# A change to a kernel

A Trainium2 kernel in raw Bass. Each change is traced through the code before it is run; then its result is given, and at the end why.

## The inputs

The reference program's inputs, by name, type and shape:

~~~text
x: float32 [128, 128, 256]
ctx_1024: float32 [128, 128, 256]
mask_1x1xSxS2_ik1: int32 [1, 1, 128, 128]
L0_attn_Wq: float32 [256, 256]
L0_attn_bq: float32 [256]
L0_attn_Wk: float32 [256, 256]
L0_attn_bk: float32 [256]
L0_attn_Wv: float32 [256, 256]
L0_attn_bv: float32 [256]
L0_attn_Wo: float32 [256, 256]
L0_attn_bo: float32 [256]
L0_xattn_wq_w: float32 [256, 256]
L0_xattn_wq_b: float32 [256]
L0_xattn_wk_w: float32 [256, 256]
L0_xattn_wk_b: float32 [256]
L0_xattn_wv_w: float32 [256, 256]
L0_xattn_wv_b: float32 [256]
L0_xattn_wo_w: float32 [256, 256]
L0_xattn_wo_b: float32 [256]
L0_ffn_W_fc: float32 [1024, 256]
L0_ffn_ln_w: float32 [1024]
L0_ffn_ln_b: float32 [1024]
L0_ffn_W_proj: float32 [256, 1024]
~~~

## The kernel

This version passes the check below. Parts that the changes do not touch are left out, as marked.

~~~python
from contextlib import ExitStack
import concourse.bass as bass
from concourse import mybir
F32, F16, BF16, I32 = mybir.dt.float32, mybir.dt.float16, mybir.dt.bfloat16, mybir.dt.int32
ALU = mybir.AluOpType
ACT = mybir.ActivationFunctionType
AX = mybir.AxisListType
P = 128
B, S, D = 128, 128, 256
H = 16
HD = D // H
F = 1024
G = 4
NG = B // G
T = G * S
KT = D // P
FT = F // P
PAIRS = H // 2
HALF = 64
# ... lines 20 to 23 left out
BLOCKS = S // VW
WS = 8.0
# ... lines 26 to 28 left out
GAMMA_EPS = 1e-6
MASKED = 1e-9
NEG = -1e30
HI, LO = 0, 1
# ... lines 33 to 39 stand in the diff
    def __init__(self, x, ctx, mask, sWq, sbq, sWk, sbk, sWv, sbv, sWo, sbo,
                 xWq, xbq, xWk, xbk, xWv, xbv, xWo, xbo, Wfc, lnw, lnb, Wp):
# ... lines 42 to 45 left out
        self.Wfc, self.lnw, self.lnb, self.Wp = Wfc, lnw, lnb, Wp
# ... lines 47 to 54 stand in the diff
        self.s2B = sb("s2B", [P, D])
        self.c2B = sb("c2B", [P, D])
        self.ident = sb("ident", [P, P])
# ... lines 58 to 69 left out
def allocators(nc, stack, program):
    sb = lambda name, shape, dt=F32: stack.enter_context(nc.sbuf_tensor(name, shape, dt))
    ps = lambda name, shape, dt=F32: stack.enter_context(nc.psum_tensor(name, shape, dt))
    sem = lambda name: program.enter_context(nc.semaphore(name))
    return sb, ps, sem
def wait(engine, sem, count):
    if not isinstance(count, int) or count > 0:
        engine.wait_ge(sem, count)
# ... lines 78 to 100 stand in the diff
            mlp.unrolled(sp, lambda i: mlp.sync(sp, i))
            mlp.await_stores(sp)
# ... lines 103 to 111 stand in the diff
        @block.scalar
        def _(act):
# ... lines 114 to 123 stand in the diff
        @block.vector
        def _(dve):
# ... lines 126 to 170 stand in the diff
        ones = sb("ones", [P, P])
        asum = sb("asum", [P, 2])
        thr = sb("thr", [P, 2])
        nthr = sb("nthr", [P, 2])
        cntW = sb("cntW", [P, 1])
        imask = sb("imask", [P, S], I32)
# ... lines 177 to 208 stand in the diff
                act.dma_start(bcol[:, n], b.rearrange("(m p) -> p m", p=P), allow_slow_non_contiguous=True).then_inc(bias_in, 16)
            for n, b in enumerate(ins.v_biases):
# ... lines 211 to 217 stand in the diff
                nc.gpsimd.memset(t[:, :], 0.0).then_inc(zeroed, 1)
# ... lines 219 to 223 left out
            nc.gpsimd.memset(ones[:, :], 1.0).then_inc(zeroed, 1)
# ... lines 225 to 228 left out
            for r in range(2):
                if r:
                    pool.wait_ge(consts, 3)
                nc.gpsimd.affine_select(out=sh.sel[:, :, :], in_=sh.sel[:, :, :], compare_op=ALU.not_equal, fill=SHIFT,
                                        base=-(HALF * r + STEP - 1), pattern=[[-2 * STEP, FT // 2], [-STEP * FT, KT]],
                                        channel_multiplier=1).then_inc(consts, 1)
        def turn_weights(pe):
            pe.wait_ge(consts, 2)
# ... lines 237 to 243 stand in the diff
                elif n == 7:
                    pe.wait_ge(bv_split, 2)
                pe.wait_ge(w_in[n], 16)
                for mt in range(KT):
                    for kt in range(KT):
# ... lines 249 to 259 stand in the diff
            for n, w in enumerate(ORDER):
                act.wait_ge(w_T, n + 1)
                nc.scalar.activation(WT[:, w, HI], bank[:, TURN[n], :].rearrange("p (k o) -> p k o", k=KT),
                                     ACT.Copy, scale=WS).then_inc(w_hi, 1)
            act.wait_ge(w_lo, 1)
        def mask_parts(dve):
            dve.wait_ge(mask_in, 16)
# ... lines 267 to 272 left out
            for n in range(2):
                half = slice(HALF * n, HALF * (n + 1))
                nc.vector.tensor_copy(maskc2[:, n], maskc[:, half].unsqueeze(1).broadcast_to([P, 2, HALF]))
                nc.vector.tensor_copy(ident2[:, n], ident[:, half].unsqueeze(1).broadcast_to([P, 2, HALF])).then_inc(dup_done, 1)
# ... lines 277 to 280 left out
        def weights_low(dve):
# ... lines 282 to 288 stand in the diff
                    for o in range(2):
# ... lines 290 to 293 left out
                        last.then_inc(order_done, 1)
                if n == 6:
# ... lines 296 to 298 left out
                    last.then_inc(bv_split, 1)
                    dve.wait_ge(bv_split, 1)
                    for c in range(2 * KT):
                        last = nc.vector.tensor_tensor(bvB[:, LO, c], bank[:, TURN[7], c:c + 1].broadcast_to([P, P]), bvB[:, HI, c], ALU.subtract)
                    last.then_inc(bv_split, 1)
                dve.wait_ge(w_hi, n + 1)
# ... lines 305 to 312 stand in the diff
                half = slice(HALF * n, HALF * (n + 1))
                for h in range(2):
                    nc.vector.tensor_copy(pick[half, h, HALF * h:HALF * (h + 1)], ident[half, half])
            dve.wait_ge(cnt_done, 1)
            nc.vector.tensor_scalar(mfloor[:, :], cntW[:, :], 0.0, NEG, ALU.is_le, ALU.mult).then_inc(cnt_done, 1)
            for jq in range(4):
                for block in range(BLOCKS):
                    nc.vector.tensor_scalar(cntL[VW * jq:VW * (jq + 1), block:block + 1], cntW[VW * block:VW * (block + 1), :], WS, None,
# ... lines 321 to 326 stand in the diff
                for h in range(2):
# ... lines 328 to 351 stand in the diff
            nc.tensor.transpose(bank[:, 5, 0:S], maskc[:, :], ident[:, :])
            for n, (rows, cols) in enumerate(((ident2, maskc), (maskc2, ident))):
                for h in range(2):
                    at = (2 * n + h) * S
                    last = nc.tensor.matmul(bank[:, 4, at:at + S], rows[:, h].rearrange("p a c -> p (a c)"), cols[:, :], start=True, stop=True)
# ... lines 357 to 425 stand in the diff
    def __init__(self, cross, g, n):
        self.cross, self.g, self.n, self.k = cross, g, n, n // 2
        self.wq, self.wk, self.wv, self.wo = range(4 if cross else 0, 8 if cross else 4)
        self.which = 1 if cross else 0
# ... lines 430 to 432 left out
        self.src = sb(n + "_src", [P, G, D])
# ... lines 434 to 439 left out
        self.xb = sb(n + "_xb", [P, 2, G, D])
# ... lines 441 to 445 left out
        self.loaded = sem(n + "_loaded")
        self.stats_done = sem(n + "_stats_done")
        self.moments = sem(n + "_moments")
        self.var_ready = sem(n + "_var_ready")
        self.rstd_ready = sem(n + "_rstd_ready")
        self.nmean_ready = sem(n + "_nmean_ready")
        self.nmr_ready = sem(n + "_nmr_ready")
        self.xn_ready = sem(n + "_xn_ready")
        self.xb_ready = sem(n + "_xb_ready")
# ... lines 455 to 459 left out
        self.qk_lo = sem(n + "_qk_lo")
# ... lines 461 to 482 left out
def attention(nc, program, ins, sh, x1_dram, x2_dram, prep):
    x_groups = ins.x.rearrange("(n b) s d -> n s b d", b=G)
# ... lines 485 to 493 left out
    with ExitStack() as stack:
        sb, ps, sem = allocators(nc, stack, program)
# ... lines 496 to 501 stand in the diff
        odd_stk = sb("odd_stk", [P, 2, 2, FT // 2, KT, T], F16)
        even.stk, odd.stk = even_stk, odd_stk
        att = sb("att", [P, KT, T])
# ... lines 505 to 516 stand in the diff
        pbank = ps("product_bank", [P, 2, 512])
# ... lines 518 to 524 left out
        def stored_by(job):
            return stored if job.cross else x1_stored
# ... lines 527 to 532 stand in the diff
        def slots(program, first, last):
            for n in range(first, last):
                program(Slot(n))
        def stacked_by(count):
            return 16 * (STACK_DMAS * count + min(count, 2))
        def stack_rows(sp, ch, job, block):
            ring = job.k % 2
            parts, done, count = ((slice(1, 3), ch.qk_hi, 4), (slice(0, 3, 2), ch.qk_lo, 2), (slice(1, 4, 2), ch.qk_lo, 4))[block]
            sp.wait_ge(done, 4 * job.k + count)
            for j in range(FT // 2):
                rows = slice(2 * HD * j, 2 * HD * (j + 1))
                sp.dma_start(ch.stk[block::STEP, ring, :, j], qk[rows, parts]).then_inc(ch.stacked, 16)
            if block == 0:
# ... lines 546 to 552 stand in the diff
                             transpose=True).then_inc(done, 16)
# ... lines 554 to 569 left out
            def load():
                if s.load:
                    source = (x1_groups if s.load.cross else x_groups)[s.load.g]
                    if s.load.cross:
                        sp.wait_ge(x1_stored, 16 * (s.load.g + 1))
                    wait(sp, a.xb_ready, s.load.k)
                    sp.dma_start(a.src[:, :, :], source).then_inc(a.loaded, 16)
# ... lines 577 to 586 left out
            def maxima():
                if s.max:
                    sp.wait_ge(a.mT_out, s.max.k + 1)
                    sp.dma_start(a.stk[STEP - 1::2 * STEP, s.max.k % 2, 0].rearrange("p j k t -> p (j k) t"),
                                 a.negmT[:, :].unsqueeze(1).broadcast_to([H, FT, T])).then_inc(a.m_in, 16)
            turn_context()
            stacks(0)
            stacks(1)
# ... lines 595 to 603 stand in the diff
                pool.wait_ge(hi_ready, count)
                nc.gpsimd.tensor_tensor(out, src, hi, ALU.subtract).then_inc(lo_ready, 1)
# ... lines 606 to 611 left out
            def low_norm():
                if s.norm:
                    low(xs[:, LO], xn[:, :, :], xs[:, HI], a.xs_hi, a.xs_lo, s.norm.k + 1)
            def residual():
# ... lines 616 to 627 stand in the diff
                    nc.gpsimd.tensor_tensor(a.xb[:, s.norm.k % 2], a.src[:, :, :], bias, ALU.add).then_inc(a.xb_ready, 1)
            def deviations():
                if s.mom:
                    pool.wait_ge(b.moments, s.mom.k + 1)
                    nc.gpsimd.tensor_tensor(b.ve[:, :], b.mv[:, :, 1], sh.eps[:, :], ALU.add).then_inc(b.var_ready, 1)
                    nc.gpsimd.tensor_tensor(b.nmean[:, :], b.mv[:, :, 0], sh.mone[:, :].broadcast_to([P, G]), ALU.mult).then_inc(b.nmean_ready, 1)
                    pool.wait_ge(b.var_ready, s.mom.k + 1)
                    wait(pool, b.xn_ready, s.mom.k)
                    nc.gpsimd.tensor_tensor(b.rstd[:, :], b.ve[:, :], sh.mhalf[:, :], ALU.pow).then_inc(b.rstd_ready, 1)
                    pool.wait_ge(b.nmean_ready, s.mom.k + 1)
                    pool.wait_ge(b.rstd_ready, s.mom.k + 1)
                    nc.gpsimd.tensor_tensor(b.nmr[:, :], b.nmean[:, :], b.rstd[:, :], ALU.mult).then_inc(b.nmr_ready, 1)
            low_context()
# ... lines 641 to 647 stand in the diff
            act = nc.scalar
# ... lines 649 to 652 left out
            def tile(n):
                if s.proj:
# ... lines 655 to 657 left out
                    act.activation(qk[:, 1 + n // 2, n % 2], pbank[:, n % 2], ACT.Identity,
                                   bias=sh.bcol[:, 2 * s.proj.which + n // 2, n % 2:n % 2 + 1]).then_inc(b.qk_hi, 1)
# ... lines 660 to 736 left out
            values_out(1)
# ... lines 738 to 746 stand in the diff
                    g, eight = divmod(m, 2)
                    dve.tensor_reduce(a.mx[:, g * H:(g + 1) * H].rearrange("p (r e j) -> p r e j", r=2, e=2)[:, :, eight],
                                      sbank[:, :, :].rearrange("p r (j k) -> p r j k", j=4), AX.X, ALU.max).then_inc(a.max_done, 1)
            def tile(n):
                if s.proj:
                    dve.wait_ge(b.qk_hi, 4 * s.proj.k + n + 1)
# ... lines 753 to 767 left out
            def outputs(ch, job, qd):
# ... lines 769 to 789 left out
                kt, side = divmod(qd, 2)
                to = att[:, kt].rearrange("p (b t c) -> p b t c", b=G, t=BLOCKS)[:, :, :, HD * side:HD * (side + 1)]
# ... lines 792 to 796 left out
            def negate():
                if s.max:
                    dve.wait_ge(a.max_done, 8 * s.max.k + 8)
                    if s.max.cross:
                        dve.scalar_tensor_tensor(a.negm[:, :], a.mx[:, :], sh.mfloor[:, :], sh.mshift[:, :].broadcast_to([P, G * H]), ALU.max, ALU.mult).then_inc(a.negm_ready, 1)
                    else:
                        dve.tensor_tensor(a.negm[:, :], a.mx[:, :], sh.mshift[:, :].broadcast_to([P, G * H]), ALU.mult).then_inc(a.negm_ready, 1)
            def masked_arguments():
# ... lines 805 to 822 stand in the diff
            else:
                masked_values()
                outputs(a, s.out, 3)
# ... lines 826 to 851 stand in the diff
                for h in range(2):
# ... lines 853 to 906 left out
            def tile(n):
                if s.proj is None:
                    return
                k = s.proj.k
# ... lines 911 to 917 stand in the diff
                    elif s.max:
                        pe.wait_ge(a.qk_lo, 4 * s.max.k + 4)
                else:
                    pe.wait_ge(b.qk_lo, 4 * k + n - 1)
                if n == 2 and s.proj.cross:
                    pe.wait_ge(c_turned, 16 * (s.proj.g + 1))
# ... lines 924 to 991 left out
            tile(3)
# ... lines 993 to 998 stand in the diff
            products(0, 1)
# ... lines 1000 to 1013 left out
            masked_values()
# ... lines 1015 to 1020 stand in the diff
            sp.wait_ge(primed, count)
        def prime_queries(dve, ch, ring, consts):
            dve.wait_ge(consts, 4)
            dve.tensor_copy(ch.stk[:, ring, 1], sh.sel[:, :, :].unsqueeze(3).broadcast_to([P, FT // 2, KT, T])).then_inc(primed, 1)
        def prime_values(dve, ch):
# ... lines 1026 to 1037 stand in the diff
    STEPS = 2 * G
    TURN_BANK = (0, 1, 2, 0, 1, 2, 0, 1)
    with ExitStack() as stack:
        sb, ps, sem = allocators(nc, stack, program)
        src = sb("ffn_src", [P, 2, G, D])
# ... lines 1043 to 1056 left out
        hnmr = sb("hnmr", [P, G])
# ... lines 1058 to 1068 stand in the diff
        xhi_ready, xlo_ready, x_turned = sem("ffn_xhi_ready"), sem("ffn_xlo_ready"), sem("ffn_x_turned")
# ... lines 1070 to 1163 left out
        def dve_body(i):
# ... lines 1165 to 1172 left out
            for half in range(2):
                k = 2 * i + half
                n, q, f = k + 1, k - 1, k - 2
                for s in range(STEPS):
# ... lines 1177 to 1206 left out
                    if s > 3 and here(n + 1):
                        if s == 4:
                            dve.wait_ge(loaded[half], 16 * ((n + 1) // 2 + 1) if isinstance(n, int) else 16 * (i + 2))
                        dve.bn_stats(stats[:, s - 4], src[:, half, s - 4]).then_inc(stats_done, 1)
        def pe_body(i):
            pe = nc.tensor
            def second(q, t):
                pe.wait_ge(glo_ready, 8 * q + t + 1)
                for b in range(G):
# ... lines 1216 to 1222 stand in the diff
            for half in range(2):
                k = 2 * i + half
                n, q, f = k + 1, k - 1, k - 2
                for s in range(STEPS):
                    if here(q):
                        if s == 0:
                            pe.wait_ge(hid_ready, 8 * (q + 1))
                        wait(pe, glo_ready, 8 * q + s - (2 if s > 2 else (5 if s == 2 else 1)))
# ... lines 1231 to 1233 left out
                    if s == 0 and here(f):
                        second(f, FT - 1)
# ... lines 1236 to 1246 stand in the diff
                        for t in ((), (), (0,), (1,), (2,), (3,), (4,), (5, 6))[s]:
                            second(q, t)
        def load_first(sp):
# ... lines 1250 to 1255 stand in the diff
            for i in range(1, NG // 2 + 1):
# ... lines 1257 to 1260 left out
        part = Program()
        part.steps, part.unrolled, part.load_first, part.await_stores = steps, unrolled, load_first, await_stores
        part.sync, part.gpsimd, part.scalar, part.vector, part.tensor = sp_body, pool_body, act_body, dve_body, pe_body
# ... lines 1264 to 1282 left out
~~~

## The check

Each version is built for the chip and then run in the instruction-level simulator with its race detector on. The run must end, and the outputs must be finite and agree with the reference within bounds. A version can fail by a data race, a semaphore race, a deadlock, NaN or inf, wrong values, a read of memory that it has not written, or a refusal by the build. The simulator fills memory that was never written with NaN and refuses most reads of bytes that still belong to an earlier tile.

## Change 1, to the kernel above

~~~diff
--- before.py
+++ after.py
@@ -33,7 +33,8 @@
 SPLITS = ((HI, HI), (LO, HI), (HI, LO))
 SQ, SK, SV, SO, XQ, XK, XV, XO = range(8)
 STACK_DMAS = 3 * FT // 2 + 1
-PREPARED = 29600
+PREPARED = 33775
+PREPARED_LATE = 528
 LEAD = 6
 CTX_RINGS = 3
 class Inputs:
@@ -47,8 +48,6 @@
 class Shared:
     def __init__(self, sb):
         self.WT = sb("WT", [P, 8, 2, KT, D], F16)
-        self.wfcT = sb("wfcT", [P, KT, F], F16)
-        self.wpT = sb("wpT", [P, FT, D], F16)
         self.bcol = sb("bcol", [P, 4, KT])
         self.boB = sb("boB", [P, 2, D])
         self.lnwc = sb("lnwc", [P, FT])
@@ -78,23 +77,32 @@
 def decoder_layer_kernel(nc, ins, out):
     x1_dram = nc.dram_tensor("x1_scratch", (B, S, D), F32, kind="Internal").ap()
     x2_dram = nc.dram_tensor("x2_scratch", (B, S, D), F32, kind="Internal").ap()
+    wfc_dram = nc.dram_tensor("wfc_scratch", (P, KT * F), F16, kind="Internal").ap()
+    wp_dram = nc.dram_tensor("wp_scratch", (P, FT * D), F16, kind="Internal").ap()
     with ExitStack() as stack, nc.Block() as block:
         sb, _, _ = allocators(nc, stack, stack)
         sh = Shared(sb)
-        prep = setup(nc, stack, ins, sh)
+        prep = setup(nc, stack, ins, sh, wfc_dram, wp_dram)
         att = attention(nc, stack, ins, sh, x1_dram, x2_dram, prep)
-        mlp = ffn(nc, stack, sh, x2_dram, out, att)
+        mlp = ffn(nc, stack, sh, x2_dram, out, att, wfc_dram, wp_dram)
         LAST = 2 * NG
         @block.sync
         def _(sp):
             att.load_first(sp)
-            prep.load_weights(sp)
-            att.slots(lambda s: att.sync(sp, s), -3, -1)
+            prep.load_weights(sp, 0, 2)
+            att.slots(lambda s: att.sync(sp, s), -3, -2)
+            prep.load_weights(sp, 2, 8)
+            att.slots(lambda s: att.sync(sp, s, loads=False), -2, -1)
+            prep.load_ffn(sp)
             att.await_primed(sp, 1)
-            att.slots(lambda s: att.sync(sp, s), -1, 0)
+            att.slots(lambda s: att.sync(sp, s, loads=False), -1, 0)
+            att.load_second(sp)
             att.await_primed(sp, 8)
+            att.slots(lambda s: att.sync(sp, s, prep.turn_made), 0, 1)
+            att.slots(lambda s: att.sync(sp, s), 1, 2)
+            prep.store_made(sp)
             att.load_context(sp)
-            att.slots(lambda s: att.sync(sp, s), 0, LAST)
+            att.slots(lambda s: att.sync(sp, s), 2, LAST)
             mlp.load_first(sp)
             mlp.sync(sp, -1)
             att.slots(lambda s: att.sync(sp, s), LAST, LAST + 2)
@@ -103,9 +111,8 @@
         @block.gpsimd
         def _(pool):
             prep.constants(pool)
-            att.slots(lambda s: att.gpsimd(pool, s), -3, -2)
-            att.slots(lambda s: att.gpsimd(pool, s, prep.bo_done), -2, -1)
-            att.slots(lambda s: att.gpsimd(pool, s), -1, LAST)
+            att.slots(lambda s: att.gpsimd(pool, s, prep.bo_done), -3, 0)
+            att.slots(lambda s: att.gpsimd(pool, s), 0, LAST)
             mlp.gpsimd(-1)
             att.slots(lambda s: att.gpsimd(pool, s), LAST, LAST + 2)
             mlp.steps(pool, mlp.gpsimd)
@@ -114,10 +121,11 @@
             prep.load_small(act)
             att.slots(att.scalar, -3, -1)
             prep.weights_high(act)
+            att.slots(att.scalar, -1, 0)
             prep.magnitudes(act)
-            att.slots(att.scalar, -1, 0)
+            att.slots(att.scalar, 0, 1)
             prep.projection_out(act)
-            att.slots(att.scalar, 0, LAST)
+            att.slots(att.scalar, 1, LAST)
             mlp.scalar(-1)
             att.slots(att.scalar, LAST, LAST + 2)
             mlp.steps(act, mlp.scalar)
@@ -126,45 +134,45 @@
             att.prime_queries(dve, att.even, 0, prep.consts)
             att.slots(att.vector, -3, -2)
             prep.mask_parts(dve)
+            att.prime_queries(dve, att.odd, 0, prep.consts)
             att.slots(att.vector, -2, -1)
             prep.weights_low(dve)
-            prep.ternary(dve)
-            att.slots(att.vector, -1, 0)
+            att.slots(lambda s: att.vector(s, late=True), -1, 0)
+            prep.bias_out(dve)
+            prep.mask_out(dve)
+            att.prime_values(dve, att.even)
+            att.prime_queries(dve, att.even, 1, prep.consts)
+            att.prime_values(dve, att.odd)
+            att.prime_queries(dve, att.odd, 1, prep.consts)
+            att.slots(lambda s: att.vector(s, prep.ternary, first=True), 0, 1)
+            att.slots(lambda s: att.vector(s, prep.tables_out), 1, 2)
             prep.mask_tables(dve)
-            prep.tables(dve)
-            prep.ternary_out(dve)
-            prep.tables_out(dve)
-            att.prime_values(dve, att.even)
-            att.prime_queries(dve, att.odd, 0, prep.consts)
-            att.prime_queries(dve, att.even, 1, prep.consts)
-            att.prime_queries(dve, att.odd, 1, prep.consts)
-            att.prime_values(dve, att.odd)
-            att.slots(att.vector, 0, LAST)
+            att.slots(att.vector, 2, LAST)
             mlp.vector(-1)
             att.slots(att.vector, LAST, LAST + 2)
             mlp.steps(dve, mlp.vector)
         @block.tensor
         def _(pe):
             prep.turn_weights(pe)
+            att.slots(att.tensor, -3, 0)
+            prep.bias_products(pe)
+            prep.mask_products(pe)
             prep.total(pe)
-            att.slots(att.tensor, -3, 0)
-            prep.mask_products(pe)
-            prep.turn_ternary(pe, att.even.qk_lo)
-            prep.table_products(pe)
-            prep.await_tables(pe)
-            att.slots(att.tensor, 0, LAST + 2)
+            att.slots(att.tensor, 0, 1)
+            prep.await_masks(pe)
+            att.slots(lambda s: att.tensor(s, prep.table_products), 1, 2)
+            att.slots(att.tensor, 2, LAST + 2)
             mlp.steps(pe, mlp.tensor)
 class Program:
     pass
-def setup(nc, program, ins, sh):
-    WT, wfcT, wpT, bcol, boB, c2B, s2B = sh.WT, sh.wfcT, sh.wpT, sh.bcol, sh.boB, sh.c2B, sh.s2B
+def setup(nc, program, ins, sh, wfc_dram, wp_dram):
+    WT, bcol, boB, c2B, s2B = sh.WT, sh.bcol, sh.boB, sh.c2B, sh.s2B
     ident, ident16, pick, mhalf = sh.ident, sh.ident16, sh.pick, sh.mhalf
     maskB, maskBT, maskcT, cntL, mfloor = sh.maskB, sh.maskBT, sh.maskcT, sh.cntL, sh.mfloor
     with ExitStack() as stack:
         sb, ps, sem = allocators(nc, stack, program)
         held = sb("held_for_attention", [P, PREPARED])
         fnat = sb("fnat", [P, 2, F * KT])
-        neg = sb("neg", [P, F * KT])
         lnb_col = sb("lnb_col", [P, FT])
         bv_col = sb("bv_col", [P, 2 * KT])
         bvB = sb("bvB", [P, 2, 2 * KT, P], F16)
@@ -177,32 +185,48 @@
         maskc = sb("maskc", [P, S])
         maskc2 = sb("maskc2", [P, 2, 2, HALF])
         ident2 = sb("ident2", [P, 2, 2, HALF])
+        identO = sb("identO", [P, P])
+        held_late = sb("held_for_outputs", [P, PREPARED_LATE])
         wnat = sb("wnat", [P, 8, KT, D])
-        wout = sb("wout", [P, 2, KT, D])
-        wpT32 = wnat[:, 0:4].rearrange("p w k d -> p (w k) d")
+        wpT = sb("wpT_made", [P, FT, D], F16)
+        neg = sb("neg", [P, F * KT])
+        tern = wnat[:, 0:4].rearrange("p w k d -> p (w k d)").bitcast(F16).rearrange("p (n e) -> p n e", n=2)
         lnB = wnat[:, 4:6].rearrange("p w k (a c) -> p (w k a) c", c=P)
-        identO = sb("identO", [P, P])
+        wfcT = wnat[:, 6:8].rearrange("p w k d -> p (w k d)").bitcast(F16)
+        wout = neg[:, 0:2 * KT * D].rearrange("p (n k d) -> p n k d", n=2, k=KT)
+        wpT32 = neg[:, :].rearrange("p (t d) -> p t d", t=FT)
         bank = ps("setup_bank", [P, 8, 512])
         w_in = [sem("w_in%d" % n) for n in range(8)]
-        f_in, bias_in, lnb_in, lnw_in, mask_in = sem("f_in"), sem("bias_in"), sem("lnb_in"), sem("lnw_in"), sem("mask_in")
+        f_in, bias_in, mask_in = sem("f_in"), sem("bias_in"), sem("mask_in")
         zeroed, consts = sem("zeroed"), sem("consts")
         w_T, w_hi, w_lo = sem("w_T"), sem("w_hi"), sem("w_lo")
-        abs_done, total_done, gamma_done, thr_done = sem("abs_done"), sem("total_done"), sem("gamma_done"), sem("thr_done")
+        abs_done, total_done, thr_done = sem("abs_done"), sem("total_done"), sem("thr_done")
         neg_done, tern_done = sem("neg_done"), sem("tern_done")
-        fc_T, fc_out, pj_T, pj_out = sem("fc_T"), sem("fc_out"), sem("pj_T"), sem("pj_out")
+        made_turned, pj_out = sem("made_turned"), sem("pj_out")
         lnb_done, c2_mm, c2_done = sem("lnb_done"), sem("c2_mm"), sem("c2_done")
         dup_done, m_mm, m_out = sem("dup_done"), sem("m_mm"), sem("m_out")
         m_done, cnt_done = sem("m_done"), sem("cnt_done")
-        bv_turned, order_done, bv_split, bo_mm, bo_done = sem("bv_turned"), sem("order_done"), sem("bv_split"), sem("bo_mm"), sem("bo_done")
+        made_stored, bv_turned, order_done, bv_split, bo_mm, bo_done = sem("made_stored"), sem("bv_turned"), sem("order_done"), sem("bv_split"), sem("bo_mm"), sem("bo_done")
         ORDER = (SQ, SK, SV, XQ, XK, XV, SO, XO)
         TURN = (6, 7, 0, 1, 2, 3, 4, 5)
-        PROJECTION = (6, 0)
-        def load_weights(sp):
-            for n, w in enumerate(ORDER):
+        def load_weights(sp, first, last):
+            for n in range(first, last):
+                w = ORDER[n]
                 sp.dma_start(wnat[:, w], ins.weights[w].rearrange("(m p) i -> p m i", p=P)).then_inc(w_in[n], 16)
+        def load_ffn(sp):
             sp.dma_start(fnat[:, 0], ins.Wfc.rearrange("(t p) d -> p t d", p=P)).then_inc(f_in, 16)
             sp.dma_start(fnat[:, 1], ins.Wp.rearrange("(t p) h -> p t h", p=P)).then_inc(f_in, 16)
-            sp.dma_start(lnb_col[:, :], ins.lnb.rearrange("(t p) -> p t", p=P), allow_slow_non_contiguous=True).then_inc(lnb_in, 16)
+            sp.dma_start(lnb_col[:, :], ins.lnb.rearrange("(t p) -> p t", p=P), allow_slow_non_contiguous=True).then_inc(f_in, 16)
+        def turn_made(sp):
+            sp.wait_ge(tern_done, 1)
+            sp.dma_start(wfcT.rearrange("p (a s) -> p a s", s=P), tern[:, 0], transpose=True).then_inc(made_turned, 16)
+            sp.wait_ge(tern_done, 2)
+            sp.dma_start(wpT[:, :, :].rearrange("p t (m s) -> p (t m) s", s=P), tern[:, 1], transpose=True).then_inc(made_turned, 16)
+        def store_made(sp):
+            sp.wait_ge(made_turned, 32)
+            sp.dma_start(wfc_dram, wfcT).then_inc(made_stored, 16)
+            sp.dma_start(wp_dram, wpT[:, :, :].rearrange("p t d -> p (t d)")).then_inc(made_stored, 16)
+            sp.wait_ge(made_stored, 32)
         def load_small(act):
             act.dma_start(imask[:, :], ins.mask[0, 0]).then_inc(mask_in, 16)
             for n, b in enumerate(ins.qk_biases):
@@ -211,7 +235,7 @@
                 act.dma_start(bv_col[:, n * KT:(n + 1) * KT], b.rearrange("(m p) -> p m", p=P), allow_slow_non_contiguous=True).then_inc(bias_in, 16)
             for n in range(2):
                 act.dma_start(boB[:, n], ins.o_biases[n].partition_broadcast(P)).then_inc(bias_in, 16)
-            act.dma_start(sh.lnwc[:, :], ins.lnw.rearrange("(t p) -> p t", p=P), allow_slow_non_contiguous=True).then_inc(lnw_in, 16)
+            act.dma_start(sh.lnwc[:, :], ins.lnw.rearrange("(t p) -> p t", p=P), allow_slow_non_contiguous=True).then_inc(bias_in, 16)
         def constants(pool):
             nc.gpsimd.memset(sh.sel[:, :, :], 0.0).then_inc(zeroed, 1)
             for t in (ident, ident16):
@@ -237,7 +261,7 @@
             for n, w in enumerate(ORDER):
                 if n == 4:
                     pe.wait_ge(order_done, 1)
-                    pe.wait_ge(bias_in, 16 * 8)
+                    pe.wait_ge(bias_in, 16 * 9)
                     nc.tensor.matmul(bank[:, TURN[7], 0:2 * KT], identO[:, :], bv_col[:, :], start=True, stop=True).then_inc(bv_turned, 1)
                 elif n == 6:
                     pe.wait_ge(order_done, 3)
@@ -249,11 +273,12 @@
                         features = wout[:, n - 6, mt, kt * P:(kt + 1) * P] if n > 5 else wnat[:, w, mt, kt * P:(kt + 1) * P]
                         last = nc.tensor.transpose(bank[:, TURN[n], kt * D + mt * P:kt * D + (mt + 1) * P], features, ident[:, :])
                 last.then_inc(w_T, 1)
+        def bias_products(pe):
             pe.wait_ge(w_lo, 8)
             for n, wo in enumerate((SO, XO)):
                 for m, (a, wp) in enumerate(SPLITS):
                     for kt in range(KT):
-                        last = nc.tensor.matmul(bank[:, 0, n * D:(n + 1) * D], bvB[:, a, n * KT + kt], WT[:, wo, wp, kt],
+                        last = nc.tensor.matmul(bank[:, 3, n * D:(n + 1) * D], bvB[:, a, n * KT + kt], WT[:, wo, wp, kt],
                                                 start=(m == 0 and kt == 0), stop=(m == 2 and kt == KT - 1))
             last.then_inc(bo_mm, 1)
         def weights_high(act):
@@ -282,7 +307,7 @@
             for side in range(2):
                 last = nc.vector.tensor_copy(by_quads(identO[:, :], side), by_heads(ident[:, :], side))
             last.then_inc(order_done, 1)
-            dve.wait_ge(bias_in, 16 * 8)
+            dve.wait_ge(bias_in, 16 * 9)
             nc.vector.tensor_scalar(bcol[:, :, :], bcol[:, :, :], WS, None, ALU.mult)
             for n, w in enumerate(ORDER):
                 if n == 4:
@@ -305,8 +330,9 @@
                 nc.vector.scalar_tensor_tensor(WT[:, w, LO].rearrange("p k o -> p (k o)"), bank[:, TURN[n], :], WS,
                                                WT[:, w, HI].rearrange("p k o -> p (k o)"),
                                                ALU.mult, ALU.subtract).then_inc(w_lo, 1)
+        def bias_out(dve):
             dve.wait_ge(bo_mm, 1)
-            nc.vector.scalar_tensor_tensor(boB[:, :, :].rearrange("p n d -> p (n d)"), bank[:, 0, :], 1.0 / WS,
+            nc.vector.scalar_tensor_tensor(boB[:, :, :].rearrange("p n d -> p (n d)"), bank[:, 3, :], 1.0 / WS,
                                            boB[:, :, :].rearrange("p n d -> p (n d)"), ALU.mult, ALU.add).then_inc(bo_done, 1)
         def mask_tables(dve):
             for n in range(2):
@@ -321,6 +347,7 @@
                                             ALU.mult).then_inc(cnt_done, 1)
             dve.wait_ge(cnt_done, 2)
             nc.vector.tensor_scalar(mfloor[:, :], mfloor[:, :], MASKED * HD ** 0.5 * SHIFT, None, ALU.add).then_inc(cnt_done, 1)
+        def mask_out(dve):
             dve.wait_ge(m_mm, 1)
             nc.vector.tensor_copy(maskcT[:, :], bank[:, 5, 0:S])
             for n, to in enumerate((maskB, maskBT)):
@@ -328,24 +355,30 @@
                     at = (2 * n + h) * S
                     last = nc.vector.tensor_scalar(to[:, h], bank[:, 4, at:at + S], NEG, None, ALU.mult)
             last.then_inc(m_out, 1)
-        def ternary(dve):
-            dve.wait_ge(total_done, 1)
-            nc.vector.tensor_scalar(thr[:, :], bank[:, 0, 0:2], 1.0 / (F * D), GAMMA_EPS, ALU.mult, ALU.add).then_inc(gamma_done, 1)
-            dve.wait_ge(gamma_done, 1)
-            nc.vector.tensor_scalar(nthr[:, :], thr[:, :], -0.5, None, ALU.mult).then_inc(thr_done, 1)
-            dve.wait_ge(thr_done, 1)
-            nc.vector.tensor_scalar(thr[:, :], thr[:, :], 0.5, None, ALU.mult).then_inc(thr_done, 1)
-            dve.wait_ge(thr_done, 2)
-            for n in range(2):
+        def ternary(dve, m):
+            by_t, by_k = "p (t k c) -> p k t c", "p (k t c) -> p k t c"
+            if m == 1:
+                dve.wait_ge(total_done, 1)
+                nc.vector.tensor_scalar(thr[:, :], bank[:, 2, 0:2], 1.0 / (F * D), GAMMA_EPS, ALU.mult, ALU.add).then_inc(thr_done, 1)
+                dve.wait_ge(thr_done, 1)
+                nc.vector.tensor_scalar(nthr[:, :], thr[:, :], -0.5, None, ALU.mult).then_inc(thr_done, 1)
+                dve.wait_ge(thr_done, 2)
+                nc.vector.tensor_scalar(thr[:, :], thr[:, :], 0.5, None, ALU.mult).then_inc(thr_done, 1)
+                dve.wait_ge(thr_done, 3)
+            if m in (1, 3):
+                n = m // 2
                 wait(dve, tern_done, n)
                 nc.vector.tensor_scalar(neg[:, :], fnat[:, n], nthr[:, n:n + 1], None, ALU.is_lt).then_inc(neg_done, 1)
+            if m in (2, 4):
+                n = m // 2 - 1
+                natural, turned = ((by_t, by_k), (by_k, by_t))[n]
+                to, src, low = tern[:, n].rearrange(turned, k=KT, t=FT), fnat[:, n].rearrange(natural, k=KT, t=FT), neg[:, :].rearrange(natural, k=KT, t=FT)
                 dve.wait_ge(neg_done, n + 1)
-                nc.vector.scalar_tensor_tensor(fnat[:, n], fnat[:, n], thr[:, n:n + 1], neg[:, :],
-                                               ALU.is_gt, ALU.subtract).then_inc(tern_done, 1)
-        def ternary_out(dve):
-            for kt in range(KT):
-                dve.wait_ge(fc_T, kt + 1)
-                nc.vector.tensor_copy(wfcT[:, kt].rearrange("p (a h) -> p a h", a=2), bank[:, 2 * kt:2 * kt + 2, :]).then_inc(fc_out, 1)
+                for k in range(KT):
+                    last = nc.vector.scalar_tensor_tensor(to[:, k], src[:, k], thr[:, n:n + 1], low[:, k], ALU.is_gt, ALU.subtract)
+                last.then_inc(tern_done, 1)
+            if m == 6:
+                tables(dve)
         def mask_products(pe):
             pe.wait_ge(w_lo, 8)
             pe.wait_ge(dup_done, 2)
@@ -357,69 +390,46 @@
             last.then_inc(m_mm, 1)
         def total(pe):
             pe.wait_ge(abs_done, 2)
-            pe.wait_ge(bo_done, 1)
-            nc.tensor.matmul(bank[:, 0, 0:2], ones[:, :], asum[:, :], start=True, stop=True).then_inc(total_done, 1)
-        def turn_ternary(pe, tiles_out):
-            fc = fnat[:, 0].rearrange("p (t d) -> p t d", t=FT)
-            pj = fnat[:, 1].rearrange("p (t h) -> p t h", t=KT)
-            pe.wait_ge(tern_done, 2)
-            for kt in range(KT):
-                for t in range(FT):
-                    last = nc.tensor.transpose(bank[:, 2 * kt + t // 4, (t % 4) * P:(t % 4 + 1) * P],
-                                               fc[:, t, kt * P:(kt + 1) * P], ident[:, :])
-                last.then_inc(fc_T, 1)
-            for half in range(2):
-                if half:
-                    pe.wait_ge(fc_out, 1)
-                else:
-                    pe.wait_ge(tiles_out, 4)
-                for t in range(4 * half, 4 * half + 4):
-                    for m in range(KT):
-                        o = (t % 2) * D + m * P
-                        last = nc.tensor.transpose(bank[:, PROJECTION[half] + t // 2 % 2, o:o + P], pj[:, m, t * P:(t + 1) * P], ident[:, :])
-                last.then_inc(pj_T, 1)
+            nc.tensor.matmul(bank[:, 2, 0:2], ones[:, :], asum[:, :], start=True, stop=True).then_inc(total_done, 1)
         def magnitudes(act):
-            act.wait_ge(f_in, 32)
+            act.wait_ge(f_in, 48)
             for n in range(2):
                 wait(act, abs_done, n)
                 nc.scalar.activation(neg[:, :], fnat[:, n], ACT.Abs, accum_out=asum[:, n:n + 1]).then_inc(abs_done, 1)
         def projection_out(act):
-            for to in (wpT32, wpT):
-                for half in range(2):
-                    act.wait_ge(pj_T, half + 1)
-                    nc.scalar.activation(to[:, 4 * half:4 * half + 4, :].rearrange("p (a t) d -> p a (t d)", a=2),
-                                         bank[:, PROJECTION[half]:PROJECTION[half] + 2, :], ACT.Copy).then_inc(pj_out, 1)
+            act.wait_ge(made_turned, 32)
+            act.wait_ge(tern_done, 2)
+            nc.scalar.activation(wpT32[:, :, :], wpT[:, :, :], ACT.Copy).then_inc(pj_out, 1)
         def tables(dve):
-            dve.wait_ge(lnb_in, 16)
-            dve.wait_ge(lnw_in, 16)
+            dve.wait_ge(f_in, 48)
+            dve.wait_ge(bias_in, 16 * 9)
             for t in range(FT):
                 nc.vector.tensor_copy(lnB[:, t, 0:HALF], lnb_col[:, t:t + 1].broadcast_to([P, HALF]))
                 last = nc.vector.tensor_copy(lnB[:, t, HALF:P], sh.lnwc[:, t:t + 1].broadcast_to([P, HALF]))
             last.then_inc(lnb_done, 1)
-        def tables_out(dve):
+        def tables_out(dve, m):
+            if m != 2:
+                return
             dve.wait_ge(c2_mm, 1)
             for n, to in enumerate((c2B, s2B)):
                 for half in range(2):
-                    last = nc.vector.tensor_copy(to[HALF * half:HALF * (half + 1), :], bank[HALF * n:HALF * (n + 1), 2, 0:D])
+                    last = nc.vector.tensor_copy(to[HALF * half:HALF * (half + 1), :], bank[HALF * n:HALF * (n + 1), 5, 0:D])
             last.then_inc(c2_done, 1)
         def table_products(pe):
             pe.wait_ge(lnb_done, 1)
-            pe.wait_ge(fc_out, 2)
+            pe.wait_ge(pj_out, 1)
             for t in range(FT):
-                if t % 4 == 0:
-                    pe.wait_ge(pj_out, t // 4 + 1)
-                last = nc.tensor.matmul(bank[:, 2, 0:D], lnB[:, t], wpT32[:, t], start=(t == 0), stop=(t == FT - 1))
+                last = nc.tensor.matmul(bank[:, 5, 0:D], lnB[:, t], wpT32[:, t], start=(t == 0), stop=(t == FT - 1))
             last.then_inc(c2_mm, 1)
-        def await_tables(pe):
+        def await_masks(pe):
             pe.wait_ge(m_out, 1)
-            pe.wait_ge(pj_out, 4)
-            pe.wait_ge(c2_done, 1)
         prep = Program()
-        prep.load_weights, prep.load_small, prep.constants = load_weights, load_small, constants
+        prep.load_weights, prep.load_ffn, prep.load_small, prep.constants = load_weights, load_ffn, load_small, constants
+        prep.turn_made, prep.store_made = turn_made, store_made
         prep.turn_weights, prep.weights_high, prep.weights_low, prep.mask_parts = turn_weights, weights_high, weights_low, mask_parts
-        prep.mask_products, prep.turn_ternary, prep.ternary, prep.ternary_out = mask_products, turn_ternary, ternary, ternary_out
+        prep.bias_products, prep.bias_out, prep.mask_products, prep.mask_out = bias_products, bias_out, mask_products, mask_out
         prep.magnitudes, prep.projection_out, prep.mask_tables, prep.total = magnitudes, projection_out, mask_tables, total
-        prep.table_products, prep.tables, prep.tables_out, prep.await_tables = table_products, tables, tables_out, await_tables
+        prep.ternary, prep.table_products, prep.tables_out, prep.await_masks = ternary, table_products, tables_out, await_masks
         prep.consts, prep.w_lo, prep.bo_done = consts, w_lo, bo_done
         return prep
 class Job:
@@ -496,6 +506,7 @@
         even_stk = sb("even_stk", [P, 2, 2, FT // 2, KT, T], F16)
         even = Chain("even", sb, sem)
         odd = Chain("odd", sb, sem)
+        held = sb("held_wait", [P, 1])
         xn = sb("xn", [P, G, D])
         xs = sb("xs", [P, 2, G, D], F16)
         qk = sb("qk", [P, 4, KT, T], F16)
@@ -505,12 +516,11 @@
         attT = sb("attT", [P, KT, T])
         ahl = sb("ahl", [P, 2, KT, T], F16)
         prob = sb("prob", [P, 3, 2, T])
-        cin = sb("ctx_in", [P, G, D])
-        chl = sb("ctx_hl", [P, CTX_RINGS, 2, G, KT, S], F16)
         rec = sb("rec", [P, QUADS, G * BLOCKS])
         ew = sb("ew", [P, BLOCKS, G, QUADS])
         ue = sb("ue", [P, BLOCKS, G, QUADS, HD + 1])
-        held = sb("held_wait", [P, 1])
+        cin = sb("ctx_in", [P, G, D])
+        chl = sb("ctx_hl", [P, CTX_RINGS, 2, G, KT, S], F16)
         sbank = ps("score_bank", [P, 2, 512])
         ebank = ps("exp_bank", [P, 2, 512])
         obank = ps("out_bank", [P, 2, 512])
@@ -527,6 +537,7 @@
         class Slot:
             def __init__(self, n):
                 job = lambda i: jobs[i] if 0 <= i < len(jobs) else None
+                self.n = n
                 self.a, self.b = (odd, even) if n % 2 else (even, odd)
                 self.past, self.out, self.exp, self.max = job(n - 3), job(n - 2), job(n - 1), job(n)
                 self.proj, self.norm, self.mom, self.load = job(n + 1), job(n + 2), job(n + 3), job(n + 4)
@@ -546,7 +557,7 @@
                 blank = ch.stk[2 * STEP - 1::2 * STEP, ring, 1, 0, 0:1].broadcast_to([H, FT, T])
                 for first in (STEP - 1, 2 * STEP - 1)[:2 if job.k < 2 else 1]:
                     sp.dma_start(ch.stk[first::2 * STEP, ring, 0].rearrange("p j k t -> p (j k) t"), blank).then_inc(ch.stacked, 16)
-        def sp_slot(sp, s):
+        def sp_slot(sp, s, extra=None, loads=True):
             a, b = s.a, s.b
             def turn(to, done):
                 sp.dma_start(to.rearrange("p a b k s -> p (a b k) s"), xs[:, :, :, :].rearrange("p a b d -> p (a b d)"),
@@ -595,9 +606,12 @@
             load_next_context()
             turn_input()
             stacks(2)
+            if extra:
+                extra(sp)
             maxima()
             store()
-            load()
+            if loads:
+                load()
         def pool_slot(pool, s, bias_done=None):
             a, b = s.a, s.b
             def low(out, src, hi, hi_ready, lo_ready, count):
@@ -616,12 +630,15 @@
                 if s.out:
                     pool.wait_ge(a.op_out, s.out.k + 1)
                     nc.gpsimd.tensor_tensor(xn[:, :, :], xn[:, :, :], a.xb[:, s.out.k % 2], ALU.add).then_inc(a.y_ready, 1)
+            def biased_first():
+                pool.wait_ge(bias_done, 1)
+                for ch in (b, a):
+                    bias = sh.boB[:, 0:1, :].broadcast_to([P, G, D])
+                    nc.gpsimd.tensor_tensor(ch.xb[:, 0], ch.src[:, :, :], bias, ALU.add).then_inc(ch.xb_ready, 1)
             def biased():
                 if s.norm:
                     if s.out:
                         pool.wait_ge(a.y_ready, s.out.k + 1)
-                    if bias_done is not None:
-                        pool.wait_ge(bias_done, 1)
                     if s.max:
                         pool.wait_ge(a.negm_ready, s.max.k + 1)
                     bias = sh.boB[:, s.norm.which:s.norm.which + 1, :].broadcast_to([P, G, D])
@@ -641,7 +658,10 @@
             low_outputs(a, s.out, 1)
             low_norm()
             residual()
-            biased()
+            if bias_done is None:
+                biased()
+            elif s.proj:
+                biased_first()
             low_outputs(b, s.exp, 0)
             deviations()
         def act_slot(s):
@@ -738,9 +758,10 @@
             maxima_in()
             split_outputs(b, s.exp, 0)
             masked_weights()
-        def dve_slot(s):
+        def dve_slot(s, between=None, late=False, first=False):
             dve = nc.vector
             a, b = s.a, s.b
+            before = Slot(s.n - 1)
             def maximum(m):
                 if s.max:
                     dve.wait_ge(a.s_mm, 8 * s.max.k + m + 1)
@@ -805,18 +826,21 @@
                 if s.max and s.max.cross:
                     dve.wait_ge(m_turned, s.max.g + 1)
                     dve.tensor_scalar(ew[:, :, :, :].rearrange("p t b q -> p (t b q)"), sbank[:, 1, 0:BLOCKS * G * QUADS], 0.0, MASKED * HD ** 0.5, ALU.min, ALU.add).then_inc(earg_ready, 1)
-            def moments():
-                if s.mom:
-                    dve.wait_ge(b.loaded, 16 * (s.mom.k + 1))
+            def moments(b, job):
+                if job:
+                    dve.wait_ge(b.loaded, 16 * (job.k + 1))
                     for g in range(G):
                         dve.bn_stats(b.stats[:, g], b.src[:, g]).then_inc(b.stats_done, 1)
-                    dve.wait_ge(b.stats_done, 4 * s.mom.k + 4)
+                    dve.wait_ge(b.stats_done, 4 * job.k + 4)
                     dve.memset(held[:, :], 0.0)
-                    wait(dve, b.var_ready, s.mom.k)
-                    wait(dve, b.nmean_ready, s.mom.k)
+                    wait(dve, b.var_ready, job.k)
+                    wait(dve, b.nmean_ready, job.k)
                     for g in range(G):
                         last = dve.bn_aggr(b.mv[:, g], b.stats[:, g])
                     last.then_inc(b.moments, 1)
+            def more(m):
+                if between:
+                    between(dve, m)
             if s.out and s.out.cross and s.exp and s.exp.cross:
                 outputs(a, s.out, 3)
                 masked_values()
@@ -826,26 +850,34 @@
             tile(0)
             turn_att(a, s.out, 1)
             maximum(0)
+            if first:
+                moments(a, before.mom)
             tile(1)
             maximum(1)
+            more(1)
             maximum(2)
+            more(2)
             tile(2)
             tile(3)
             maximum(3)
+            more(3)
             outputs(b, s.exp, 0)
             maximum(4)
+            more(4)
             maximum(5)
             outputs(b, s.exp, 1)
             turn_att(b, s.exp, 0)
             maximum(6)
+            more(6)
             outputs(b, s.exp, 2)
             maximum(7)
             negate()
-            moments()
+            if not late:
+                moments(b, s.mom)
             masked_arguments()
         def den_jobs(job):
             return sum(1 for other in crosses if other.n < job.n and other.n % 2 == job.n % 2)
-        def pe_slot(s):
+        def pe_slot(s, extra=None):
             pe = nc.tensor
             a, b = s.a, s.b
             def add_mask(bank, mask):
@@ -911,7 +943,7 @@
                 if n == 0:
                     pe.wait_ge(b.x_turned, 16 * (k + 1))
                     if s.proj.n == 0:
-                        pe.wait_ge(prep.w_lo, 8)
+                        pe.wait_ge(prep.w_lo, 2)
                 if n < 2:
                     if s.exp:
                         pe.wait_ge(b.v_ready, 2 * s.exp.k + n + 1)
@@ -993,6 +1025,8 @@
             shifted(1)
             scores(2)
             shifted(2)
+            if extra:
+                extra(pe)
             weighted(0)
             scores(3)
             shifted(3)
@@ -1015,6 +1049,10 @@
             weighted(3)
         def load_first(sp):
             sp.dma_start(even.src[:, :, :], x_groups[0]).then_inc(even.loaded, 16)
+        def load_second(sp):
+            for ch, g in ((even, 2), (odd, 3)):
+                sp.wait_ge(ch.xb_ready, 1)
+                sp.dma_start(ch.src[:, :, :], x_groups[g]).then_inc(ch.loaded, 16)
         def load_context(sp):
             sp.dma_start(cin[:, :, :], ctx_groups[0]).then_inc(c_loaded, 16)
         def await_primed(sp, count):
@@ -1026,12 +1064,12 @@
             dve.memset(ch.vals[:, G * H * VC:], 0.0).then_inc(primed, 1)
             dve.memset(ch.vals[:, 0:G * H * VC].rearrange("p (a c) -> p a c", c=VC)[:, :, HD:VC], WS).then_inc(primed, 1)
         part = Program()
-        part.slots, part.load_first, part.load_context, part.await_primed = slots, load_first, load_context, await_primed
+        part.load_second, part.slots, part.load_first, part.load_context, part.await_primed = load_second, slots, load_first, load_context, await_primed
         part.prime_queries, part.prime_values, part.even, part.odd = prime_queries, prime_values, even, odd
         part.sync, part.gpsimd, part.scalar, part.vector, part.tensor = sp_slot, pool_slot, act_slot, dve_slot, pe_slot
         part.stored = stored
         return part
-def ffn(nc, program, sh, x2_dram, out, before):
+def ffn(nc, program, sh, x2_dram, out, before, wfc_dram, wp_dram):
     x2_groups = x2_dram.rearrange("(n b) s d -> n s b d", b=G)
     out_groups = out.rearrange("(n b) s d -> n s b d", b=G)
     HF = F // 2
@@ -1058,11 +1096,14 @@
         ghl = sb("ghl", [P, 2, FT, T], F16)
         y = sb("ffn_y", [P, 2, G, D])
         held = sb("ffn_held_wait", [P, 2, G + 1])
+        wfcT = sb("wfcT", [P, KT, F], F16)
+        wpT = sb("wpT", [P, FT, D], F16)
         hbk = ps("hbk", [P, 2, HF])
         tbk = ps("tbk", [P, 3, T])
         ybk = ps("ybk", [P, G, D])
         loaded = [sem("ffn_even_loaded"), sem("ffn_odd_loaded")]
         stored = [sem("ffn_even_stored"), sem("ffn_odd_stored")]
+        made_loaded = sem("made_loaded")
         stats_done = sem("ffn_stats_done")
         moments, var_ready, rstd_ready = sem("ffn_moments"), sem("ffn_var_ready"), sem("ffn_rstd_ready")
         nmr_ready, xn_ready, xc_ready = sem("ffn_nmr_ready"), sem("ffn_xn_ready"), sem("ffn_xc_ready")
@@ -1216,7 +1257,7 @@
                     if t == 0 and b % 2 == 0:
                         wait(pe, y_ready, 4 * (q - 1) + b + 2)
                     for part in (HI, LO):
-                        last = pe.matmul(ybk[:, b], ghl[:, part, t, b * S:(b + 1) * S], sh.wpT[:, t],
+                        last = pe.matmul(ybk[:, b], ghl[:, part, t, b * S:(b + 1) * S], wpT[:, t],
                                          start=(t == 0 and part == HI and b % 2 == 0), stop=(t == FT - 1 and part == LO),
                                          skip_group_check=True)
                 last.then_inc(y_mm, 1)
@@ -1236,11 +1277,13 @@
                     if here(k):
                         if s == 0:
                             pe.wait_ge(x_turned, 16 * (k + 1))
+                            if isinstance(k, int) and k == 0:
+                                pe.wait_ge(made_loaded, 32)
                         wait(pe, hid_ready, 8 * k + s - 1)
                         for part in (HI, LO):
                             for kt in range(KT):
                                 last = pe.matmul(hbk[:, s % 2], xhl[:, half, part, s // 2, kt],
-                                                 sh.wfcT[:, kt, s % 2 * HF:(s % 2 + 1) * HF],
+                                                 wfcT[:, kt, s % 2 * HF:(s % 2 + 1) * HF],
                                                  start=(part == HI and kt == 0), stop=(part == LO and kt == KT - 1))
                         last.then_inc(h_mm, 1)
                     if here(q):
@@ -1250,6 +1293,8 @@
             sp.wait_ge(before.stored, 16 * (NG - 2))
             for n in range(2):
                 sp.dma_start(src[:, n], x2_groups[n]).then_inc(loaded[n], 16)
+            sp.dma_start(wfcT[:, :, :].rearrange("p k f -> p (k f)"), wfc_dram).then_inc(made_loaded, 16)
+            sp.dma_start(wpT[:, :, :].rearrange("p t d -> p (t d)"), wp_dram).then_inc(made_loaded, 16)
         def unrolled(sp, body):
             body(0)
             sp.wait_ge(before.stored, 16 * NG)
~~~

### Trace

1. Diff in order.
 - PREPARED grows 29600→33775 floats, and PREPARED_LATE is added.
 - wfcT and wpT leave Shared. They become fp16 scratch in DRAM, loaded into new ffn tiles.
 - All five engine programs are reordered.
 - setup() gains aliases: tern, lnB and wfcT in wnat; wout and wpT32 in neg.
 - f_in absorbs lnb_in, and bias_in absorbs lnw_in.
 - bias_products moves to bank 3, total to bank 2, table products to bank 5.
 - ternary is spread over slot 0, and DMA transposes replace PE transposes.
 - Attention tiles are reordered: `held_wait` early, cin and chl last.
 - Loads for slots -2 and -1 become load_second.
 - biased_first is added, moments are moved, and `prep.w_lo` drops 8→2.

2. Space. Setup bytes, summed from the sizes: held 135100, fnat to 151484, small tiles to 157704, held_late to 159816, wnat to 176200, wpT to 180296, neg to 188488. Shared shrinks by 8192. The old attention phase needed 106500 bytes for its printed tiles up to prob, plus 21248 for rec, ew, ue, cin and chl (QUADS and BLOCKS taken as 4), plus two chains and the old Shared. Chain sizes are partly left out, so a full total cannot be formed.

3. Which setup tiles do attention tiles cover? Stacks, chains, xn, xs, qk, odd_stk, att and attT come first. ahl (4096) plus prob (12288) is 16384, the size of fnat. A chain of 22492 bytes would put ahl+prob exactly on fnat, which fits its visible members, but part of the chain is left out. prob is first written for job 0 as `s.exp`, in slot 1. ACT passes `act.wait_ge(tern_done, 2)` before slot 1, and tern_done 2 follows the last fnat read. On that layout this line orders the overlay.

4. cntW is read by mask_tables, now after DVE slot 1. It lies at about 154116. With that chain size, ue covers 151996 to 156348, so cntW sits under ue. ue is cross-only, and no cross exp runs by slot 1. With a chain about 4 KiB larger, prob would cover it; the deciding lines are left out.

5. Aliases. tern covers wnat[0:4]: PE read SQ, SK and SV in turn_weights, and SO was copied into wout; DVE passed w_hi 8 and writes tern later. neg holds wout until the transposes n=6,7. ACT's weights_high waits `w_T` 8 before magnitudes writes neg. neg for n=1 waits tern_done 1, after the first tern read of neg. wpT32 overwrites neg only after tern_done 2. lnB uses wnat[4:6] and wfcT wnat[6:8], both free by then.

6. Layout of the transposed weights. For n=0 the source is (t k c) and tern is (k t c), so block a = 8k+t. `"p (a s)"` then gives wfcT[c, k, 128t+s]. For n=1 the source is (k t c) and tern is (t k c), the blocks are 2t+k, and wpT[p, t, (m s)] follows. Both agree with ffn's indexing. All these transposes are issued from SP. The Trainium skill says two transposing streams corrupt each other, and SP is one stream. Dtype is 2 bytes, destination SBUF.

7. Counts. bias_in: 4+2+2+1 = 9 DMAs, waits 144. f_in: 3 DMAs, every wait 48. thr_done steps 1, 2, 3. primed: 4 query copies plus 4 value memsets = 8. made_turned 32, made_stored 32, made_loaded 32 each wait for all their DMAs.

8. Does w_lo 2 expose anything? PE slot -1 computes q and k of job 0; ORDER begins SQ, SK, so two increments cover those weights. pbank is banks 6 and 7, and TURN[0:2] = (6, 7): the same two increments mark their evacuation. Values of job 0 belong to a later slot, after bias_products waited `w_lo` 8.

9. Deadlock over loads? Pool slot -1 waits bo_done. DVE bias_out follows DVE slot -1, and bo_mm follows PE slot -1. biased_first then raises xb_ready for even and odd. SP load_second loads groups 2 and 3. DVE slot 0 runs `moments(a, before.mom)`: slot 0 has a=even, before.mom is job 2, k=1, needs loaded 32. Pool, held in slot -1 deviations, then proceeds. Slot 0's own moments serve job 3 on odd. No cycle.

10. Deadlock over ternary? DVE m=4 needs PE scores of job 0, whose stacks SP issued in slot -1, and m_in is not needed yet. SP slot 0 waits tern_done after stacks(2) and before maxima, so nothing that leads to m=4 waits on it. ACT waits made_turned only after its slot 0.

11. PSUM in slot 1. Table products write bank 5 after shifted(2), and tables_out reads it at more(2). PE no longer waits c2_done: can weighted(1) enter bank 5 first? weighted(0) comes after shifted(2), so the pattern suggests weighted(1) after scores(4). scores(4) needs maximum(3), which follows more(2) on DVE. The intervening PE lines are left out. Bank 2 (total) is read at m=1 of slot 0, and ebank carries exponents only from slot 1.

12. await_masks now follows PE slot 0. Slot 0's maxima are those of job 0, which is not cross, and shifted scores run only for `s.exp`, so slot 0 need not read maskB; the add_mask calls are left out.

13. load_context against table_products: cin or chl may cover lnB or wpT32. SP slot 1 ends with maxima, which waits mT_out of job 1, which follows negate, which follows tables_out's c2_mm wait. load_context is later still. Ordered.

14. ffn's new tiles come last in its layout and are loaded at load_first, before slots 64 and 65, after `before.stored` 480. If they lay on the odd chain, a race could follow. The tiles before them are partly left out, so no overlap is shown. PE waits made_loaded 32 at k=0, so writer precedes reader.

15. Weighing. No printed line shows a failure. The riskiest accesses are ACT's prob writes over fnat, closed by `act.wait_ge(tern_done, 2)`, and the early ffn weight loads, whose addresses cannot be settled. Were something to fail, a data race by overlay would be met first. The forecast is a pass.

Verdict before the run: it passes the check (chance of passing: 66 in 100).

### Result

The version failed with a data race.

~~~text
RaceCondition: Single-core race (core 0)
WRITE(out_bank) without proper synchronization with prior op READ(setup_bank) which is DVE instruction #129, but this WRITE is only synchronized with DVE instructions through #127.
Prior Instruction I-7880 : DVE TensorCopy out=[dt.float32@c2B_set+16384:[[256, 64], [1, 256]]] in=[dt.float32@setup_bank_set+2560:[[4096, 64], [1, 256]]] 
Current Instruction I-7890 : DVE StreamTranspose wait:S[even_pv_done]>=1 out=[dt.float32@out_bank_set+512:[[1024, 128], [1, 512]]] in=[dt.float32@out_bank_set:[[1024, 128], [1, 512]]]  update:S[even_o_turned]++1
~~~

## Trying a fix

The message names two DVE instructions on bank 5. The earlier is `tables_out`'s TensorCopy for n=0, half=1: its input offset 2560 is 5*512, and its output offset 16384 is 64*256. The later StreamTranspose writes `out_bank` at 512; by allocation order that is likely the same physical bank. Even with its `even_pv_done` wait it is ordered only through DVE #127, short of the copy, #129. The old `await_tables` made PE wait for `c2_done` before attention, so PE's later signals carried the copies' completion back to DVE. The change replaced it with `await_masks`, and `c2_done` now has no waiter. Step 11 looked only at PE entering bank 5. DVE must itself wait for the copies. A PE wait before the slot would deadlock, since the products run inside that slot.

~~~diff
--- before.py
+++ after.py
@@ -416,4 +416,5 @@
                     last = nc.vector.tensor_copy(to[HALF * half:HALF * (half + 1), :], bank[HALF * n:HALF * (n + 1), 5, 0:D])
             last.then_inc(c2_done, 1)
+            dve.wait_ge(c2_done, 1)
         def table_products(pe):
             pe.wait_ge(lnb_done, 1)
~~~

After the wait, every later DVE write follows all four copies, whose last one raises `c2_done` to 1. The count is reached by work already issued on DVE, so no new cycle of waits appears, and no space changes. PE's scores from `scores(4)` on follow `maximum(3)`, which now follows the wait too. The other moved bank reads keep `m_out` or `thr_done` behind them. What remains is a hidden second race, chiefly the ffn weight loads over tiles whose addresses are partly left out. Chance of passing: 72 in 100.

The patched version read memory that it had not written, or went out of bounds.

~~~text
RuntimeError: Attempt to read data for sbuf tensor cntW (id: 34) accessed memory that's potentially conflicting with
  - prob (line 70, 
~~~

### A second try, on top of the first

The first try's race is no longer reported; another fault now shows. The message, cut after "line 70,", says a read of `cntW` conflicts with `prob`. Step 4 left this open. The printed sizes put `cntW` at about 154116. `cin` (4096) and `chl` (12288) together equal `wnat`; if they lie on it from 159816, then `rec`, `ew` and `ue` (4864) and `prob` (12288) before them put `prob` at 142664 to 154952, over `cntW`. `prob` is first written in slot 1, as step 3 says, but the change moved `mask_tables`, which reads `cntW`, behind DVE slot 1. It must run before those bytes change hands. Its old place, right after slot -1, serves: `mask_tables` waits there only for `cnt_done`, and ACT's `tern_done` 2 wait then orders its reads before `prob`.

~~~diff
--- before.py
+++ after.py
@@ -141,4 +141,5 @@
             prep.bias_out(dve)
             prep.mask_out(dve)
+            prep.mask_tables(dve)
             att.prime_values(dve, att.even)
             att.prime_queries(dve, att.even, 1, prep.consts)
@@ -147,5 +148,4 @@
             att.slots(lambda s: att.vector(s, prep.ternary, first=True), 0, 1)
             att.slots(lambda s: att.vector(s, prep.tables_out), 1, 2)
-            prep.mask_tables(dve)
             att.slots(att.vector, 2, LAST)
             mlp.vector(-1)
~~~

DVE reads `cntW` before slot 0, and ACT reaches slot 1 only after `tern_done` 2, which DVE raises later, so the overlay is ordered. The outputs `pick`, `cntL` and `mfloor` are used later and lie outside the setup tiles, as far as printed. No semaphore count or space total changes. Slot 1's other setup reads lie in `wnat`, `neg` and PSUM, past `prob`. The early ffn loads over partly unknown addresses remain the main risk. Chance of passing: 77 in 100.

The patched version passed the check.

The runs confirm both repairs together; the patched version was not run on a chip. It cures both faults and gives up only the late place of `mask_tables`. No run tested the move of `mask_tables` alone. The byte layout in the second cause rests on left-out lines; the message names only the pair of tiles. "PE wait for `c2_done` before attention" is too wide: `await_tables` came after slots -3 to -1. "DVE must itself wait for the copies" is too strict: a TensorE wait for `c2_done` after `extra(pe)` and before `weighted(0)` should carry the same order to VectorE, though no run tried it and part of that slot is left out.

## Why change 1 failed

For the checker, program order on VectorE does not by itself order a write after an earlier read: that rule comes from the first message. On a chip harm there is unlikely (not run), so the first repair may serve the checker alone: the Trainium skill's PSUM page calls VectorE's queue strict FIFO, and `maximum(3)` stands between the copies and the next `outputs` call.

The second rule: a setup tile's last read must precede the overlay's first write. `mask_tables` used to run before slot 0.

The trace in hindsight. Step 11 went wrong. It had the right bank, the right readers and the missing wait ("PE no longer waits c2_done"). It then tested only TensorE as the next writer: "can weighted(1) enter bank 5 first?" The failing writer is VectorE itself, likely in the outputs that follow `weighted(0)`. After `extra(pe)` the TensorE slot prints `weighted(0)` before `scores(3)`, so `even_pv_done` need not wait for `scores(3)`; the message puts the proven order at #127, before all four copies. A search for `c2_done` would have shown an increment with no printed wait left, on reads of a bank that `obank` takes over.

Step 4 found the second fault's tile and reader, and said that a larger chain would put `prob` over `cntW`, but leaned on a chain size that step 3 had fitted to put `ahl` and `prob` on `fnat`. The printed sizes offered another fit: `cin` and `chl` together equal `wnat`, which sets `prob` over `cntW`. Neither fit was proven, so the late read should have counted as a risk in step 15, which named other accesses as the riskiest.

One byte sum is off: the old tiles up to `prob` come to 106496, and step 2's 106500 includes the 4 bytes of `held_wait`, which the old order puts after `ue`. Step 1 counts `lnB` among the gained aliases, but it lay in `wnat` before the change. In step 13, SP slot 1 does not end with `maxima`: `store` and `load` follow it, and the order argued there stands.

To carry over. When a change deletes the only wait on a semaphore, take the accesses its increment covers and find the next writer of those bytes on every engine, the same engine included (the next reader too, where the accesses are writes; and in PSUM the next access by another engine to that bank and quadrant, reads included), and the wait that proves those accesses finished. When it moves a read later, do the same for the bytes that the read needs.
